# A change to a kernel

A Trainium2 kernel in raw Bass. Each change is traced through the code before it is run; then its result is given, and at the end why.

## The inputs

The reference program's inputs, by name, type and shape:

~~~text
L0_attn_x: float32 [8, 256, 128]
L0_attn_Wq: float32 [128, 128]
L0_attn_Wk: float32 [128, 128]
L0_attn_Wv: float32 [128, 128]
L0_attn_norm_w: float32 [8, 16]
L0_attn_Wo: float32 [128, 128]
L0_attn_bo: float32 [128]
L0_attn_diff_weight: float32 []
L0_ffn_Wqkv: float32 [6, 128, 3072]
L0_ffn_q_scale: float32 [6, 64]
L0_ffn_k_scale: float32 [6, 64]
L0_ffn_Wo: float32 [6, 1024, 128]
L0_ffn_ln_g: float32 [6, 128]
L0_ffn_ln_b: float32 [6, 128]
L0_ffn_W1: float32 [6, 128, 682]
L0_ffn_b1: float32 [6, 682]
L0_ffn_W2: float32 [6, 341, 128]
L0_ffn_b2: float32 [6, 128]
L1_attn_Wk: float32 [128, 128]
L1_attn_Wq: float32 [128, 128]
L1_attn_Wo: float32 [128, 128]
L1_attn_bo: float32 [128]
L1_ffn_w_gate: int32 [384, 128]
L1_ffn_w_up: int32 [384, 128]
L1_ffn_w_down: int32 [128, 384]
~~~

## The kernel

This version passes the check below. Parts that the changes do not touch are left out, as marked.

~~~python
import numpy as np
from contextlib import ExitStack
import concourse.bass as bass
from concourse import mybir
P = 128
GROUPS, QUADS, WINDOWS, WIN = 2, 4, 8, 32
SEQS, TOKENS = GROUPS * QUADS, WINDOWS * WIN
TILES = GROUPS * WINDOWS
BATCH = 512
BATCHES = SEQS * TOKENS // BATCH
DEPTH, HEADS, DH = 6, 16, 64
PAIRS = HEADS // 2
INNER = HEADS * DH
FF = int(P * 4 * 2 / 3)
FFC = [128, 128, FF - 256]
QK_SCALE = 8.0
HID = 384
PASSES = 2
MASKED = -1e30
def shape_constants():
# ... lines 21 to 25 left out
    base = ((half + np.float32(0.4 * DH)) / np.float32(1.4 * DH)).astype(np.float64)
    power = (t.astype(np.float64) - TOKENS // 2) / (WIN // 2)
    scale = base[None, :] ** power[:, None]
    scale = np.concatenate([scale, scale], -1)
    sign = np.where(np.arange(DH) < DH // 2, -1.0, 1.0)[None, :]
    cos, sin = np.cos(freqs), np.sin(freqs) * sign
    tabs = np.stack([cos * scale, sin * scale, cos / scale, sin / scale])
    tabs = tabs.reshape(4, WINDOWS, 1, WIN, DH)
    tabs = np.broadcast_to(tabs, (4, WINDOWS, QUADS, WIN, DH))
    tabs = tabs.reshape(4, WINDOWS, P, DH).transpose(2, 0, 1, 3)
# ... lines 36 to 39 left out
    mask = np.stack([np.concatenate(x, 1) for x in ([own, none], [prev, own], [own, prev])], 1)
    return (np.ascontiguousarray(tabs, np.float32), np.ascontiguousarray(mask, np.float32),
            np.eye(P, dtype=np.float32))
def macaron(nc, x, w, cst, out, stop_after=99):
    fp32, bf16, i32 = mybir.dt.float32, mybir.dt.bfloat16, mybir.dt.int32
    ALU, ACT, AX = mybir.AluOpType, mybir.ActivationFunctionType, mybir.AxisListType
    with ExitStack() as ctx:
        ctx.enter_context(nc.allow_non_contiguous_dma(reason="a layer's vectors, one element a partition"))
        def sb(name, shape, dt=fp32):
            return ctx.enter_context(nc.sbuf_tensor(name, shape, dt))
        def sem(name):
# ... lines 51 to 57 stand in the diff
        mean_w = sb("mean_w", [P, P])
        mhalf = sb("mhalf", [P, 1])
        zero_bf = sb("zero_bf", [P, P], bf16)
        mask_bf = sb("mask_bf", [P, 3, DH], bf16)
        tabs = sb("tabs", [P, 4, WINDOWS, DH])
# ... lines 63 to 67 left out
        lnp = sb("lnp", [P, 3])
        qks = sb("qks", [P, 2, DH])
        rot = sb("rot", [P, 4, WINDOWS, DH])
        xst = sb("xst", [P, 2, P])
        sq = sb("sq", [P, 2, BATCH])
        t1 = sb("t1", [P, 2, 4, BATCH])
        t2 = sb("t2", [P, 2, BATCH])
# ... lines 75 to 98 stand in the diff
        pn_ring = t1f[:, 0:2, :].rearrange("p r (t k) -> p r t k", t=2)
        pnT = t1f[:, 2:4, :].rearrange("p r (t k) -> p r t k", t=2)
# ... lines 101 to 115 left out
        QB = [ctx.enter_context(nc.psum_tensor(f"QB{i}", [P, BATCH], fp32)) for i in range(2)]
        TB = [ctx.enter_context(nc.psum_tensor(f"TB{i}", [P, BATCH], fp32)) for i in range(2)]
        SB = [ctx.enter_context(nc.psum_tensor(f"SB{i}", [P, BATCH], fp32)) for i in range(2)]
        OB = [ctx.enter_context(nc.psum_tensor(f"OB{i}", [P, BATCH], fp32)) for i in range(2)]
        LNB = [QB[0], QB[1], TB[0], TB[1]]
        FFB = [SB[0], SB[1], OB[0], OB[1]]
# ... lines 122 to 130 stand in the diff
            a_on a_sq a_ss a_ve a_rs a_dg a_bc a_on2 a_y a_yt
            on_T on_ev out_st""".split()
        S = {n: sem(n) for n in names}
        def batch(b, t):
            g, h = divmod(b, 2)
            return t[:, g, 1 + 4 * h:5 + 4 * h, :].rearrange("p w c -> p (w c)")
# ... lines 137 to 141 left out
        def run(stack, attention, ffn):
# ... lines 143 to 145 left out
        DIFF = 0
        DHS = [16, 8]
        QS = [8.0 ** -0.5, float(P) ** -0.5]
        UNITS = [8, 16]
        ROWS = 16
# ... lines 151 to 158 left out
        CREDIT = 2
# ... lines 160 to 167 left out
        def _(sp):
            sp.sem_inc(S["vj_ld0"], 128)
            sp.sem_inc(S["vj_ld1"], 128)
# ... lines 171 to 174 left out
            for s, src in enumerate(natural(x)):
                g, j = divmod(s, QUADS)
                sp.dma_start(nat[32 * j:32 * j + 32, g * WINDOWS:(g + 1) * WINDOWS, :], src).then_inc(S["x_ld"], 16)
            for k, n in enumerate(("L0_attn_Wq", "L0_attn_Wk", "L0_attn_Wv", "L0_attn_Wo", "L1_attn_Wq", "L1_attn_Wk", "L1_attn_Wo")):
                sp.dma_start(wraw[:, k, :], w[n]).then_inc(S["raw_ld"], 16)
            for k, src in ((0, w["L0_attn_diff_weight"].unsqueeze(0).to_broadcast([P, 1])),
# ... lines 181 to 189 stand in the diff
                    sp.wait_ge(S["qkv_done"], G * 6)
                    sp.dma_start(wqkv[:, :], w["L0_ffn_Wqkv"][bass.ds(l, 1), :, :].rearrange("a p n -> p (a n)"),
                                 max_dma_last_dim=16384).then_inc(S["wqkv_ld"], 16)
                    sp.wait_ge(S["tab_done"], L * 4 + 4)
# ... lines 194 to 201 left out
                    for half in range(2):
                        o = half * FF
                        sp.dma_start(b1[:, 3 * half:3 * half + 2], w["L0_ffn_b1"][bass.ds(l, 1), o:o + 256].rearrange("a (m p) -> p (a m)", p=P)).then_inc(S["ff_ld"], 16)
                        sp.dma_start(b1[0:FFC[2], 3 * half + 2:3 * half + 3], w["L0_ffn_b1"][bass.ds(l, 1), o + 256:o + FF].rearrange("a p -> p a")).then_inc(S["ff_ld"], 16)
                    for k, n in enumerate(("L0_ffn_ln_g", "L0_ffn_ln_b", "L0_ffn_b2")):
                        sp.dma_start(lnp[:, k:k + 1], w[n][bass.ds(l, 1), :].rearrange("a p -> p a")).then_inc(S["ff_ld"], 16)
                    def spread(G, w_par, g):
# ... lines 209 to 220 stand in the diff
                sp.dma_start(dst, nat[32 * j:32 * j + 32, g * WINDOWS:(g + 1) * WINDOWS, :]).then_inc(S["out_st"], 16)
            sp.wait_ge(S["out_st"], 16 * SEQS)
        @block.gpsimd
        def _(gp):
            gp.memset(ones[:, :], 1.0).then_inc(S["cst_done"], 1)
            gp.wait_ge(S["cst_done"], 5)
            def power(N):
# ... lines 228 to 250 stand in the diff
                    with gp.Fori(0, SEQS) as q:
                        gp.wait_ge(S["a_ve"], q + 2)
                        gp.tensor_tensor(ars[:, :], ave[:, :], mhalf[:, 0:1].to_broadcast([P, 2]), ALU.pow).then_inc(S["a_rs"], 1)
            def ffn(q, N0, xb):
                power(N0)
            def stack(p, N0, xb):
                power(N0)
                with gp.Fori(0, DEPTH) as l:
                    G, L = tile0(p, l), layer0(p, l)
# ... lines 260 to 269 left out
                    with gp.Fori(0, WINDOWS) as v:
                        for g in range(2):
                            project(G + v * 2 + g, g)
                    power(ln_no(p, l))
# ... lines 274 to 280 stand in the diff
                pe.sem_inc(S[n], k)
            pe.wait_ge(S["cst_ld"], 48)
            pe.wait_ge(S["cst_done"], 5)
            pe.wait_ge(S["mask_done"], 1)
            pe.wait_ge(S["x_ld"], 16 * SEQS)
            def to_features():
                for b in range(BATCHES):
                    for t in range(4):
                        last = pe.transpose(LNB[b][:, P * t:P * t + P], nat[:, 4 * b + t, :], ident[:, :])
                    last.then_inc(S["xt_done"], 1)
            def norm(N, src, ready):
# ... lines 292 to 294 left out
                for b in range(BATCHES):
                    pe.wait_ge(S["ln_sqd"], N * BATCHES + b + 1)
                    for t in range(4):
                        last = pe.matmul(SB[0][:, 4 * b + t:4 * b + t + 1], sqd[:, b, P * t:P * t + P], mean_w[:, 0:1],
                                         start=(b == 0 and t == 0), stop=True, skip_group_check=True)
                    last.then_inc(S["ln_ss"], 1)
                for b in range(BATCHES):
                    pe.wait_ge(S["ln_dg"], N * TILES + 4 * b + 4)
                    pe.wait_ge(S["ln_cen"], N * BATCHES + b + 1)
                    pe.matmul(LNB[b][:, :], ones[:, :], sqd[:, b, :], start=True, stop=True).then_inc(S["ln_bc"], 1)
# ... lines 305 to 402 stand in the diff
                def up(b):
                    pe.wait_ge(S["ln_out"], L * BATCHES + b + 1)
# ... lines 405 to 410 left out
                def down(b):
# ... lines 412 to 415 left out
                    for c in range(3):
                        last = pe.matmul(TB[b % 2][:, :], w2[0:FFC[c], c, :], hh[0:FFC[c], b % 2, c, :],
# ... lines 418 to 428 left out
            def ffn(q, N0, xb):
# ... lines 430 to 437 left out
                L = PASSES * DEPTH + q
# ... lines 439 to 533 left out
            def stack(p, N0, xb):
                norm(N0, lambda b: batch(b, X), x_ready(xb))
                with pe.Fori(0, DEPTH) as l:
                    G, L, N = tile0(p, l), layer0(p, l), ln_no(p, l)
# ... lines 538 to 553 left out
            def to_tokens():
                for b in range(BATCHES):
                    pe.wait_ge(S["x_done"], X_TOTAL)
                    for t in range(4):
                        last = pe.transpose(LNB[b][:, P * t:P * t + P], batch(b, X)[:, P * t:P * t + P], ident[:, :])
# ... lines 559 to 561 left out
        def _(act):
# ... lines 563 to 570 stand in the diff
            for n, k in (("aqk_ev", 4), ("ae_done", ROWS), ("at_ev", UNITS[0]), ("a_sq", 1)):
                act.sem_inc(S[n], k)
# ... lines 573 to 579 left out
            def stage(G, wx, g):
                act.wait_ge(S["qkv_done"], (G - 1) * 6)
                yt = Y[:, g, bass.ds(wx, 2), :].rearrange("p a (j i) -> p a j i", i=WIN)
                xt = xst[:, g, :].rearrange("p (a j i) -> p a j i", a=1, i=WIN)
# ... lines 584 to 640 stand in the diff
                K = L * (BATCHES * 3) + CREDIT
# ... lines 642 to 645 left out
            def attention(kind, N0, xb):
                squares(N0)
                units = UNITS[kind]
                with act.Fori(0, SEQS) as s:
# ... lines 650 to 657 left out
                    for i in range(ROWS + 3):
                        if i < ROWS:
# ... lines 660 to 666 left out
                            for t in range(2):
                                last = act.activation(pe_ring[:, i % 4, t, :], LNB[i % 4][:, TOKENS * t:TOKENS * t + TOKENS], ACT.Exp,
# ... lines 669 to 674 left out
                    if kind == DIFF:
                        act.wait_ge(S["a_on"], Q + 1)
                        act.activation(osq, OB[0][:, 0:TOKENS], ACT.Square).then_inc(S["a_sq"], 1)
            def stack(p, N0, xb):
                squares(N0)
# ... lines 680 to 695 stand in the diff
                    for i in range(3 * BATCHES):
# ... lines 697 to 702 left out
            for b in range(BATCHES):
                act.wait_ge(S["on_T"], b + 1)
                act.activation(nat[:, 4 * b:4 * b + 4, :].rearrange("p t e -> p (t e)"), LNB[b][:, :], ACT.Copy).then_inc(S["on_ev"], 1)
        @block.vector
        def _(dve):
# ... lines 708 to 720 stand in the diff
            dve.tensor_copy(mask_bf[:, :, :].rearrange("p a b -> p (a b)"), xs[:, 3, 0:3 * DH]).then_inc(S["mask_done"], 1)
            dve.tensor_copy(ident_bf[:, :], ident[:, :]).then_inc(S["cst_done"], 1)
# ... lines 723 to 734 stand in the diff
                    ready(b)
                    dve.tensor_tensor(cen[:, b, :], src(b), LNB[b][:, :], ALU.subtract).then_inc(S["ln_cen"], 1)
# ... lines 737 to 749 left out
                if affine:
# ... lines 751 to 806 stand in the diff
                return lambda b: dve.wait_ge(S["x_done"], xb)
            def ffn(q, N0, xb):
# ... lines 809 to 816 left out
                L = PASSES * DEPTH + q
# ... lines 818 to 881 left out
                            dve.tensor_scalar(drc[:, 1, i, :], drc[:, 0, i, :], vec[:, 1:2], None, ALU.mult).then_inc(S["ad_done"], 1)
# ... lines 883 to 891 left out
                            dve.tensor_reduce(nm[:, i, :], LNB[i % 4][:, :].rearrange("p (t k) -> p t k", t=2), AX.X, ALU.max, negate=True).then_inc(S["am_done"], 1)
# ... lines 893 to 913 left out
            def stack(p, N0, xb):
                norm(N0, lambda b: batch(b, X), x_ready(xb), lambda b: batch(b, Y), None, "y_ready")
                with dve.Fori(0, DEPTH) as l:
# ... lines 917 to 934 stand in the diff
                        dve.tensor_copy(dst[0:64], own[0:64]).then_inc(S["xs_done"], 1)
                        dve.tensor_copy(dst[64:P, :, :, 1:WIN], own[64:P, :, :, 0:WIN - 1]).then_inc(S["xs_done"], 1)
                        dve.tensor_copy(dst[64:P, :, :, 0:1], bef[64:P, :, :, WIN - 1:WIN]).then_inc(S["xs_done"], 1)
# ... lines 938 to 940 left out
                    norm(N, lambda b: xs[:, b, :], staged, lambda b: cen[:, b, :],
                         lambda b: L * BATCHES + b + 1, None)
# ... lines 943 to 949 stand in the diff
                        dve.wait_ge(S["gelu_done"], K + i + 1)
# ... lines 951 to 989 left out
~~~

## The check

Each version is built for the chip and then run in the instruction-level simulator with its race detector on. The run must end, and the outputs must be finite and agree with the reference within bounds. A version can fail by a data race, a semaphore race, a deadlock, NaN or inf, wrong values, a read of memory that it has not written, or a refusal by the build. The simulator fills memory that was never written with NaN and refuses most reads of bytes that still belong to an earlier tile. The race detector takes semaphore waits and drains, with what follows from them, as order. Queue order serves between TensorE's matmuls and transposes, except in the row-tile case below; on another engine it does not order a compute instruction's write after an earlier compute instruction's read, whatever the distance. It also counts as data races, when nothing orders them, two engines on one PSUM bank and 32-partition quadrant, reads included; two matmuls from different row tiles of one tiling mode into one bank and quadrant; and two Pool instructions in which different Q7 cores both read or both write the same 16 partitions, the cores being counted from each operand's start partition. A wait on an engine's compute instruction covers its earlier compute instructions. Most reads of SBUF or PSUM bytes last written under another tensor's name are refused, padding included.

## Change 1, to the kernel above

~~~diff
--- before.py
+++ after.py
@@ -51,7 +51,6 @@
             return ctx.enter_context(nc.semaphore(name))
         X = sb("X", [P, GROUPS, WINDOWS + 1, P])
         Y = sb("Y", [P, GROUPS, WINDOWS + 1, P])
-        Y2 = sb("Y2", [P, GROUPS, WINDOWS + 1, P])
         ident = sb("ident", [P, P])
         ident_bf = sb("ident_bf", [P, P], bf16)
         ones = sb("ones", [P, P])
@@ -75,24 +74,24 @@
         ss = sb("ss", [P, 2, 32])
         rn = sb("rn", [P, 2, 2, 32])
         qT = sb("qT", [P, PAIRS, P])
-        kT = [sb(f"kT{g}", [P, PAIRS, QUADS, 2, WIN]) for g in range(2)]
-        mx = sb("mx", [P, 2, 2, PAIRS])
+        kT = [sb(f"kT{g}", [P, PAIRS, QUADS, 2, 2, WIN]) for g in range(2)]
+        mx = sb("mx", [P, 2, HEADS])
         pr = sb("pr", [P, 2, PAIRS, 2, DH])
         sm = sb("sm", [P, 2, HEADS])
         rs = sb("rs", [P, 2, HEADS])
         pT = sb("pT", [P, PAIRS, P])
-        vs = sb("vs", [P, 2, 2, BATCH])
-        vj = [sb(f"vj{g}", [P, QUADS, BATCH]) for g in range(2)]
+        vj = [sb(f"vj{g}", [P, QUADS, 2, BATCH]) for g in range(2)]
         osb = sb("osb", [P, PAIRS, 2, DH])
         oT = sb("oT", [P, PAIRS, 2, P])
         xs = sb("xs", [P, BATCHES, BATCH])
+        vs = xs[:, :, :].rearrange("p (g a) n -> p g a n", g=2)
         cen = sb("cen", [P, BATCHES, BATCH])
         sqd = sb("sqd", [P, BATCHES, BATCH])
         ve = sb("ve", [P, TILES])
         rstd = sb("rstd", [P, TILES])
         wraw = sb("wraw", [P, 7, P])
-        iraw = sb("iraw", [P, 3, HID], i32)
-        wi = sb("wi", [P, 3, HID])
+        iraw = tabs[:, :, :, :].rearrange("p a w d -> p (a w d)")[:, 0:3 * HID].rearrange("p (m n) -> p m n", m=3).bitcast(i32)
+        wi = vj[0][:, :, :, :].rearrange("p j a n -> p (j a n)")[:, 0:3 * HID].rearrange("p (m n) -> p m n", m=3)
         vec = sb("vec", [P, 8])
         t1f = t1[:, :, :, :].rearrange("p g c n -> p (g c) n")
         pe_ring = pr[:, :, :, :, :].rearrange("p g m a k -> p (g m a k)").rearrange("p (r t k) -> p r t k", r=4, k=TOKENS)
@@ -122,9 +121,9 @@
         names = """cst_ld cst_done mask_done ln_xn x_ld xt_done xt_ev
             ln_mean ln_cen ln_sqd ln_ss ln_ve ln_rs ln_dg ln_bc ln_out
             wqkv_ld wo_ld ff_ld qs_ld tab_done xst_done
-            qkv_done sq_done ss_done rot_done add_done nrm_max nrm_pow qk_done v_done vj_ld0 vj_ld1
+            qkv_done sq_done ss_done rot_done add_done nrm_max nrm_pow qn_done kn_done v_done vj_ld0 vj_ld1
             qkt_done qkt_ev sc_done mx_done sub_done exp_done sum_done rs_done
-            pt_done pt_ev pv_done on_done ot_done ot_ev y_done y2_done
+            pt_done pt_ev pv_done on_done ot_done ot_ev y_done y_add
             xs_done h_done gelu_done hm_done f_done y_ready x_done
             raw_ld int_ld vec_done wt_done wt_ev wdup_done wi_cv wi_done wi_ev n_out
             ys_done aqk_done aqk_ev av_done av_ev as_done am_done ae_done ac_done ad_done an_half an_done at_done at_ev apv_done
@@ -181,9 +180,6 @@
                            (3, w["L0_attn_norm_w"].rearrange("h (d o) -> (h d) o", o=1)),
                            (4, w["L0_attn_bo"].rearrange("(p o) -> p o", o=1)), (6, w["L1_attn_bo"].rearrange("(p o) -> p o", o=1))):
                 sp.dma_start(vec[:, k:k + 1], src).then_inc(S["raw_ld"], 16)
-            for k, n in enumerate(("L1_ffn_w_gate", "L1_ffn_w_up")):
-                sp.dma_start(iraw[:, k, :].rearrange("p (c d) -> p c d", d=P), w[n].rearrange("(c p) d -> p c d", p=P)).then_inc(S["int_ld"], 16)
-            sp.dma_start(iraw[:, 2, :], w["L1_ffn_w_down"]).then_inc(S["int_ld"], 16)
             def stack(p, N0, xb):
                 with sp.Fori(0, DEPTH) as l:
                     G, L = tile0(p, l), layer0(p, l)
@@ -209,12 +205,17 @@
                         sp.wait_ge(S["v_done"], G * 2 + 2)
                         for j in range(QUADS):
                             for h2 in range(2):
-                                sp.dma_start(vj[g][64 * h2 + 32 * w_par:64 * h2 + 32 * w_par + 32, j, :],
+                                sp.dma_start(vj[g][64 * h2 + 32 * w_par:64 * h2 + 32 * w_par + 32, j, h2, :],
                                              vs[32 * j:32 * j + 32, g, h2, :]).then_inc(S[f"vj_ld{g}"], 16)
                     with sp.Fori(0, WINDOWS // 2) as wp:
                         for k in range(4):
                             spread(G + wp * 4 + k, k // 2, k % 2)
             run(stack, lambda *a: None, lambda *a: None)
+            if stop_after > 3:
+                sp.wait_ge(S["tab_done"], 4 * DEPTH * PASSES + 4)
+                for k, n in enumerate(("L1_ffn_w_gate", "L1_ffn_w_up")):
+                    sp.dma_start(iraw[:, k, :].rearrange("p (c d) -> p c d", d=P), w[n].rearrange("(c p) d -> p c d", p=P)).then_inc(S["int_ld"], 16)
+                sp.dma_start(iraw[:, 2, :], w["L1_ffn_w_down"]).then_inc(S["int_ld"], 16)
             sp.wait_ge(S["on_ev"], 4)
             for s, dst in enumerate(natural(out)):
                 g, j = divmod(s, QUADS)
@@ -228,23 +229,27 @@
                 gp.wait_ge(S["ln_ve"], N + 1)
                 gp.tensor_tensor(rstd[:, :], ve[:, :], mhalf[:, 0:1].to_broadcast([P, TILES]), ALU.pow).then_inc(S["ln_rs"], 1)
             def project(G, g):
-                for c in range(4):
-                    gp.wait_ge(S["rot_done"], G * 8 + 2 * c + 2)
-                    gp.tensor_tensor(t1[:, g, c, :], t1[:, g, c, :], t2[:, c % 2, :], ALU.add).then_inc(S["add_done"], 1)
-                gp.wait_ge(S["nrm_max"], G + 1)
-                gp.wait_ge(S["qk_done"], (G - 1) * 2)
-                gp.tensor_tensor(rn[:, g, 1, :], rn[:, g, 0, :], mhalf[:, 0:1].to_broadcast([P, 32]), ALU.pow).then_inc(S["nrm_pow"], 1)
-                gp.wait_ge(S["nrm_pow"], G + 1)
+                for k in range(2):
+                    for c in (2 * k, 2 * k + 1):
+                        gp.wait_ge(S["rot_done"], G * 8 + 2 * c + 2)
+                        gp.tensor_tensor(t1[:, g, c, :], t1[:, g, c, :], t2[:, c % 2, :], ALU.add).then_inc(S["add_done"], 1)
+                    gp.wait_ge(S["nrm_max"], G * 2 + k + 1)
+                    if k == 0:
+                        gp.wait_ge(S["qn_done"], G - 1)
+                    else:
+                        gp.wait_ge(S["kn_done"], G - 1)
+                    gp.tensor_tensor(rn[:, g, 1, 16 * k:16 * k + 16], rn[:, g, 0, 16 * k:16 * k + 16],
+                                     mhalf[:, 0:1].to_broadcast([P, 16]), ALU.pow).then_inc(S["nrm_pow"], 1)
+                gp.wait_ge(S["nrm_pow"], G * 2 + 2)
                 gp.wait_ge(S["add_done"], G * 4 + 4)
-                for k in range(2):
-                    t = t1[:, g, 2 * k:2 * k + 2, :].rearrange("p c (h d) -> p (c h) d", d=DH)
-                    r = rn[:, g, 1, 16 * k:16 * k + 16].unsqueeze(2).to_broadcast([P, 16, DH])
-                    gp.tensor_tensor(t, t, r, ALU.mult).then_inc(S["qk_done"], 1)
-            gp.sem_inc(S["nrm_pow"], CREDIT)
+                t = t1[:, g, 2:4, :].rearrange("p c (h d) -> p (c h) d", d=DH)
+                r = rn[:, g, 1, 16:32].unsqueeze(2).to_broadcast([P, 16, DH])
+                gp.tensor_tensor(t, t, r, ALU.mult).then_inc(S["kn_done"], 1)
+            gp.sem_inc(S["nrm_pow"], 2 * CREDIT)
             gp.sem_inc(S["tab_done"], 4)
             gp.sem_inc(S["a_rs"], 1)
             gp.sem_inc(S["add_done"], 4 * CREDIT)
-            gp.sem_inc(S["qk_done"], 2 * CREDIT)
+            gp.sem_inc(S["kn_done"], CREDIT)
             def attention(kind, N0, xb):
                 power(N0)
                 if kind == DIFF:
@@ -274,7 +279,7 @@
             run(stack, attention, ffn)
         @block.tensor
         def _(pe):
-            for n, k in (("qkv_done", 6), ("qkt_done", 4), ("sc_done", 1), ("pt_done", 2), ("pv_done", 1), ("ot_done", 2)):
+            for n, k in (("qkv_done", 6), ("qkt_done", 4), ("sc_done", 2), ("pt_done", 2), ("pv_done", 2), ("ot_done", 2)):
                 pe.sem_inc(S[n], k * CREDIT)
             for n, k in (("y_done", 1), ("aqk_done", 4), ("av_done", 1), ("as_done", ROWS), ("at_done", UNITS[0]), ("apv_done", 1),
                          ("a_ss", 1), ("a_bc", 1), ("a_y", 1)):
@@ -305,98 +310,101 @@
             def qkv(G, g, chunks):
                 for c in chunks:
                     if c < 2:
-                        pe.wait_ge(S["v_done"], G * 2 - 2 + c + 1)
+                        pe.wait_ge(S["v_done"], G * 2 - 1 + c)
                     else:
-                        pe.wait_ge(S["rot_done"], G * 8 + 2 * (c - 2) + 2)
+                        pe.wait_ge(S["rot_done"], G * 8 + 2 * c - 2)
                     pe.matmul(QB[c % 2][:, :], xst[:, g, :], wqkv[:, BATCH * c:BATCH * c + BATCH],
                               start=True, stop=True).then_inc(S["qkv_done"], 1)
+            def transposes(src, free, done):
+                for k in range(2):
+                    free(k)
+                    for m in range(4):
+                        last = pe.transpose(TB[k][:, P * m:P * m + P], src(4 * k + m), ident[:, :])
+                    last.then_inc(S[done], 1)
+            def q_transposes(G, g):
+                pe.wait_ge(S["qn_done"], G + 1)
+                transposes(lambda m: t1[:, g, m // 4, P * (m % 4):P * (m % 4) + P],
+                           lambda k: pe.wait_ge(S["pt_ev"], G * 2 - 1 + k), "qkt_done")
+            def k_transposes(G, g):
+                pe.wait_ge(S["kn_done"], G + 1)
+                transposes(lambda m: t1[:, g, 2 + m // 4, P * (m % 4):P * (m % 4) + P],
+                           lambda k: pe.wait_ge(S["qkt_ev"], G * 6 + k + 1), "qkt_done")
+            def scores(G, g, mask):
+                pe.wait_ge(S["sub_done"], G * 2)
+                for k in range(2):
+                    if k:
+                        pe.wait_ge(S["qkt_ev"], G * 6 + 6)
+                    pe.matmul(SB[k][:, :].rearrange("p (m k) -> p m k", k=DH), ident_bf[:, :],
+                              mask_bf[:, mask:mask + 1, :].to_broadcast([P, 8, DH]), start=True, stop=True)
+                for m in range(PAIRS):
+                    for j in range(QUADS):
+                        last = pe.matmul(SB[m // 4][32 * j:32 * j + 32, P * (m % 4):P * (m % 4) + P],
+                                         qT[:, m, 32 * j:32 * j + 32],
+                                         kT[g][:, m, j, :, :, :].rearrange("p a s k -> p (a s k)"),
+                                         start=False, stop=True, skip_group_check=True)
+                    if m % 4 == 3:
+                        last.then_inc(S["sc_done"], 1)
             def p_transposes(G, g):
-                pe.wait_ge(S["exp_done"], G + 1)
-                for b in range(2):
-                    if b == 0:
-                        pe.wait_ge(S["ot_ev"], G * 2)
-                    for m in range(4):
-                        mm = 4 * b + m
-                        last = pe.transpose(TB[b][:, P * m:P * m + P],
-                                            pr[:, g, mm, :, :].rearrange("p a b -> p (a b)"), ident[:, :])
-                    last.then_inc(S["pt_done"], 1)
-            def o_transposes(G):
-                pe.wait_ge(S["on_done"], G * 2 + 2)
-                for b in range(2):
-                    for m in range(4):
-                        mm = 4 * b + m
-                        last = pe.transpose(TB[b][:, P * m:P * m + P],
-                                            osb[:, mm, :, :].rearrange("p a b -> p (a b)"), ident[:, :])
-                    last.then_inc(S["ot_done"], 1)
+                def free(k):
+                    pe.wait_ge(S["exp_done"], G * 2 + k + 1)
+                    pe.wait_ge(S["ot_ev"], G * 2 - 1 + k)
+                transposes(lambda m: pr[:, g, m, :, :].rearrange("p a b -> p (a b)"), free, "pt_done")
+            def values(G, g, v_no, y_no):
+                pe.wait_ge(S["y_add"], y_no)
+                pe.wait_ge(S["on_done"], G * 2)
+                pe.wait_ge(S[f"vj_ld{g}"], v_no * 128)
+                pe.wait_ge(S["pt_ev"], G * 2 + 2)
+                for m in range(PAIRS):
+                    for j in range(QUADS):
+                        last = pe.matmul(OB[m // 4][32 * j:32 * j + 32, P * (m % 4):P * (m % 4) + P],
+                                         pT[:, m, 32 * j:32 * j + 32], vj[g][:, j, :, DH * m:DH * m + DH],
+                                         start=True, stop=True, skip_group_check=True)
+                    if m % 4 == 3:
+                        last.then_inc(S["pv_done"], 1)
+            def o_transposes(G, b):
+                def free(k):
+                    pe.wait_ge(S["on_done"], G * 2 + k + 1)
+                    if b:
+                        pe.wait_ge(S["qkt_ev"], G * 6 + 10 + 2 * k)
+                transposes(lambda m: osb[:, m, :, :].rearrange("p a b -> p (a b)"), free, "ot_done")
             def output(G):
                 pe.wait_ge(S["ot_ev"], G * 2 + 2)
                 for m in range(PAIRS):
                     last = pe.matmul(OB[0][:, 0:2 * P], wo[:, m, :], oT[:, m, :, :].rearrange("p g c -> p (g c)"),
                                      start=(m == 0), stop=(m == PAIRS - 1))
                 last.then_inc(S["y_done"], 1)
-            def qk_transposes(G, g):
-                for b in range(4):
-                    pe.wait_ge(S["qk_done"], G * 2 + 1 + b // 2)
-                    if b >= 2:
-                        pe.wait_ge(S["qkt_ev"], G * 4 + b - 1)
-                    for m in range(4):
-                        last = pe.transpose(TB[b % 2][:, P * m:P * m + P], t1[:, g, b, P * m:P * m + P], ident[:, :])
-                    last.then_inc(S["qkt_done"], 1)
-            def scores(G, g, mask):
-                pe.wait_ge(S["sub_done"], G * 2)
-                for h2 in range(2):
-                    if h2:
-                        pe.wait_ge(S["qkt_ev"], G * 4 + 4)
-                    pe.matmul(SB[h2][:, :].rearrange("p (m k) -> p m k", k=DH), ident_bf[:, :],
-                              mask_bf[:, mask:mask + 1, :].to_broadcast([P, PAIRS, DH]),
-                              start=True, stop=True)
-                for m in range(PAIRS):
-                    for h2 in range(2):
-                        for j in range(QUADS):
-                            last = pe.matmul(SB[h2][32 * j:32 * j + 32, DH * m:DH * m + DH],
-                                             qT[64 * h2:64 * h2 + 64, m, 32 * j:32 * j + 32],
-                                             kT[g][64 * h2:64 * h2 + 64, m, j, :, :].rearrange("p s k -> p (s k)"),
-                                             start=False, stop=True, skip_group_check=True)
-                last.then_inc(S["sc_done"], 1)
-            def attend(G0, n, base, first, run=None):
-                a, b, c = run or (True, True, True)
+            def attend(G0, n, base, first, parts=(True, True, True)):
+                a, b, c = parts
                 g = n % 2
                 G = base + n
                 if a:
                     if n == 0 and first:
                         pe.wait_ge(S["wqkv_ld"], G0[1] * 16 + 16)
                     pe.wait_ge(S["xst_done"], G * 3 + 3)
-                    qkv(G, g, range(0, 3))
+                    qkv(G, g, (0, 1))
+                if b:
+                    q_transposes(G - 1, 1 - g)
                 if c:
-                    p_transposes(G - 2, g)
+                    values(G - 2, g, G0[2] + (n - 2) // 2 + 2, G0[2] + (n - 2 - g) // 2 + 1)
+                if b:
+                    k_transposes(G - 1, 1 - g)
                 if a:
-                    qkv(G, g, range(3, 6))
+                    qkv(G, g, (2,))
                 if c:
-                    pe.wait_ge(S["y2_done"], G0[2] + (n - 2 - g) // 2 + 1)
-                    pe.wait_ge(S["pt_ev"], (G - 2) * 2 + 2)
-                    pe.wait_ge(S[f"vj_ld{g}"], (G0[2] + ((n - 2) // 2 + 2)) * 128)
-                    pe.wait_ge(S["on_done"], (G - 2) * 2)
-                    for h2 in range(2):
-                        pe.matmul(OB[h2][:, 0:DH], zero_bf[:, :], zero_bf[:, 0:DH], start=True, stop=True)
-                    for m in range(PAIRS):
-                        for h2 in range(2):
-                            for j in range(QUADS):
-                                last = pe.matmul(OB[h2][32 * j:32 * j + 32, DH * m:DH * m + DH],
-                                                 pT[64 * h2:64 * h2 + 64, m, 32 * j:32 * j + 32],
-                                                 vj[g][64 * h2:64 * h2 + 64, j, DH * m:DH * m + DH],
-                                                 start=False, stop=True, skip_group_check=True)
-                    last.then_inc(S["pv_done"], 1)
+                    o_transposes(G - 2, b)
+                if a:
+                    qkv(G, g, (3,))
                 if b:
-                    qk_transposes(G - 1, 1 - g)
-                    w_ = (n - 1) // 2
-                    mask = 0 if (first and n - 1 < 2) else (1 if w_ % 2 else 2)
+                    mask = 0 if (first and n - 1 < 2) else (1 if (n - 1) // 2 % 2 else 2)
                     scores(G - 1, 1 - g, mask)
-                if c:
-                    o_transposes(G - 2)
-                    if g == 1:
-                        if n == 3 and first:
-                            pe.wait_ge(S["wo_ld"], G0[1] * 16 + 16)
-                        output(G - 2)
+                if c and g == 1:
+                    if n == 3 and first:
+                        pe.wait_ge(S["wo_ld"], G0[1] * 16 + 16)
+                    output(G - 2)
+                if a:
+                    qkv(G, g, (4, 5))
+                if b:
+                    p_transposes(G - 1, 1 - g)
             def feed_forward(p, L, N):
                 pe.wait_ge(S["ff_ld"], (L + 1) * 160)
                 K = L * (BATCHES * 3) + CREDIT
@@ -563,8 +571,8 @@
             act.sem_inc(S["sq_done"], 4 * CREDIT)
             act.sem_inc(S["xst_done"], 3 * CREDIT)
             act.sem_inc(S["v_done"], 2 * CREDIT)
-            act.sem_inc(S["qkt_ev"], 4 * CREDIT)
-            act.sem_inc(S["exp_done"], CREDIT)
+            act.sem_inc(S["qkt_ev"], 6 * CREDIT)
+            act.sem_inc(S["exp_done"], 2 * CREDIT)
             act.sem_inc(S["pt_ev"], 2 * CREDIT)
             act.sem_inc(S["ot_ev"], 2 * CREDIT)
             act.sem_inc(S["gelu_done"], CREDIT)
@@ -584,57 +592,58 @@
                 act.activation(xt[0:64], yt[0:64, 1:2], ACT.Copy).then_inc(S["xst_done"], 1)
                 act.activation(xt[64:P, :, :, 1:WIN], yt[64:P, 1:2, :, 0:WIN - 1], ACT.Copy).then_inc(S["xst_done"], 1)
                 act.activation(xt[64:P, :, :, 0:1], yt[64:P, 0:1, :, WIN - 1:WIN], ACT.Copy).then_inc(S["xst_done"], 1)
-            def softmax_exp(G, g):
-                act.wait_ge(S["sub_done"], G * 2 + 2)
-                t = pr[:, g, :, :, :].rearrange("p m a k -> p (m a k)")
-                act.activation(t, t, ACT.Exp, scale=QK_SCALE).then_inc(S["exp_done"], 1)
-            def attend(base, n, w0, run=(True, True, True)):
-                a, b, c = run
+            def attend(base, n, w0, y_no, parts=(True, True, True)):
+                a, b, c = parts
                 g, G = n % 2, base + n
-                if a and n == 0:
-                    stage(G, w0, 0)
-                if a and n < 3:
-                    stage(G + 1, w0 + (n + 1) // 2, 1 - g)
-                if c:
-                    softmax_exp(G - 2, g)
                 def square(c4):
                     act.wait_ge(S["qkv_done"], G * 6 + c4 + 1)
                     act.wait_ge(S["ss_done"], G * 4 + c4 - 1)
                     act.activation(sq[:, c4 % 2, :], QB[c4 % 2][:, :], ACT.Square).then_inc(S["sq_done"], 1)
                 if a:
-                    for c4 in range(3):
-                        square(c4)
+                    if n == 0:
+                        stage(G, w0, 0)
+                    square(0)
+                    square(1)
+                    if n < 3:
+                        stage(G + 1, w0 + (n + 1) // 2, 1 - g)
+                if b:
+                    slot = ((n - 1) // 2) % 2
+                    act.wait_ge(S["sc_done"], (G - 1) * 2)
+                    for k in range(4):
+                        act.wait_ge(S["qkt_done"], (G - 1) * 4 + k + 1)
+                        if k < 2:
+                            act.activation(qT[:, 4 * k:4 * k + 4, :], TB[k][:, :].rearrange("p (m q) -> p m q", m=4), ACT.Copy).then_inc(S["qkt_ev"], 1)
+                        else:
+                            for h2 in range(2):
+                                r = slice(64 * h2, 64 * h2 + 64)
+                                act.activation(kT[1 - g][r, 4 * k - 8:4 * k - 4, :, h2, slot, :],
+                                               TB[k % 2][r, :].rearrange("p (m j q) -> p m j q", m=4, q=WIN), ACT.Copy).then_inc(S["qkt_ev"], 1)
+                if a:
+                    square(2)
                 if c:
-                    act.wait_ge(S["pv_done"], G - 2)
+                    act.wait_ge(S["y_done"], y_no + 1)
                     for k in range(2):
-                        act.wait_ge(S["pt_done"], (G - 2) * 2 + k + 1)
-                        act.activation(pT[:, 4 * k:4 * k + 4, :].rearrange("p m q -> p (m q)"), TB[k][:, :], ACT.Copy).then_inc(S["pt_ev"], 1)
+                        act.wait_ge(S["ot_done"], (G - 2) * 2 + k + 1)
+                        act.activation(oT[:, 4 * k:4 * k + 4, g, :], TB[k][:, :].rearrange("p (m q) -> p m q", m=4), ACT.Copy).then_inc(S["ot_ev"], 1)
                 if a:
                     square(3)
-                    act.wait_ge(S[f"vj_ld{g}"], (ynow[0] + 2) * 128)
-                    act.wait_ge(S["pv_done"], G - 1)
+                    act.wait_ge(S[f"vj_ld{g}"], (y_no + 2) * 128)
+                    act.wait_ge(S["pv_done"], G * 2 - 2)
                     for k in range(2):
                         act.wait_ge(S["qkv_done"], G * 6 + 5 + k)
                         act.activation(vs[:, g, :, 256 * k:256 * k + 256].rearrange("p a (m d) -> p m a d", d=DH),
                                        QB[k][:, :].rearrange("p (m a d) -> p m a d", a=2, d=DH), ACT.Copy).then_inc(S["v_done"], 1)
                 if b:
-                    slot = ((n - 1) // 2) % 2
-                    act.wait_ge(S["sc_done"], G - 1)
-                    for k in range(4):
-                        act.wait_ge(S["qkt_done"], (G - 1) * 4 + k + 1)
-                        if k < 2:
-                            dst = qT[:, 4 * k:4 * k + 4, :]
-                            src = TB[k % 2][:, :].rearrange("p (m q) -> p m q", m=4)
-                        else:
-                            dst = kT[1 - g][:, 4 * k - 8:4 * k - 4, :, slot, :]
-                            src = TB[k % 2][:, :].rearrange("p (m j q) -> p m j q", m=4, q=WIN)
-                        act.activation(dst, src, ACT.Copy).then_inc(S["qkt_ev"], 1)
-                if c:
-                    act.wait_ge(S["y_done"], ynow[0] + 1)
                     for k in range(2):
-                        act.wait_ge(S["ot_done"], (G - 2) * 2 + k + 1)
-                        act.activation(oT[:, 4 * k:4 * k + 4, g, :], TB[k][:, :].rearrange("p (m q) -> p m q", m=4), ACT.Copy).then_inc(S["ot_ev"], 1)
-            ynow = [None]
+                        act.wait_ge(S["sub_done"], (G - 1) * 2 + k + 1)
+                        t = pr[:, 1 - g, 4 * k:4 * k + 4, :, :].rearrange("p m a k -> p (m a k)")
+                        act.activation(t, t, ACT.Exp, scale=QK_SCALE).then_inc(S["exp_done"], 1)
+                    act.wait_ge(S["pv_done"], G * 2 - 2)
+                    for k in range(2):
+                        act.wait_ge(S["pt_done"], (G - 1) * 2 + k + 1)
+                        act.activation(pT[:, 4 * k:4 * k + 4, :].rearrange("p m q -> p (m q)"), TB[k][:, :], ACT.Copy).then_inc(S["pt_ev"], 1)
+                    if n == 3:
+                        pass
             def ffn(q, N0, xb):
                 squares(N0)
                 L = PASSES * DEPTH + q
@@ -680,16 +689,14 @@
                 with act.Fori(0, DEPTH) as l:
                     G, L, N = tile0(p, l), layer0(p, l), ln_no(p, l)
                     act.wait_ge(S["y_ready"], (L + p + 1) * BATCHES)
+                    W = L * WINDOWS
                     for n in range(4):
-                        ynow[0] = L * WINDOWS + (n - 2) // 2
-                        attend(G, n, 0, (True, n >= 1, n >= 2))
+                        attend(G, n, 0, W + (n - 2) // 2, (True, n >= 1, n >= 2))
                     with act.Fori(1, WINDOWS // 2) as v:
                         for n in range(4):
-                            ynow[0] = L * WINDOWS + v * 2 + (n - 2) // 2
-                            attend(G + v * 4, n, v * 2)
+                            attend(G + v * 4, n, v * 2, W + v * 2 + (n - 2) // 2)
                     for n in range(2):
-                        ynow[0] = L * WINDOWS + WINDOWS + (n - 2) // 2
-                        attend(G + TILES, n, 0, (False, n == 0, True))
+                        attend(G + TILES, n, 0, W + WINDOWS + (n - 2) // 2, (False, n == 0, True))
                     squares(N)
                     K = L * (BATCHES * 3) + CREDIT
                     act.wait_ge(S["ff_ld"], (L + 1) * 160)
@@ -708,13 +715,14 @@
             dve.sem_inc(S["rot_done"], 8 * CREDIT)
             dve.sem_inc(S["ss_done"], 4 * CREDIT)
             dve.sem_inc(S["mx_done"], 2 * CREDIT)
-            dve.sem_inc(S["nrm_max"], CREDIT)
+            dve.sem_inc(S["nrm_max"], 2 * CREDIT)
+            dve.sem_inc(S["qn_done"], CREDIT)
             dve.sem_inc(S["sub_done"], 2 * CREDIT)
             dve.sem_inc(S["sum_done"], CREDIT)
             dve.sem_inc(S["rs_done"], CREDIT)
             dve.sem_inc(S["on_done"], 2 * CREDIT)
             dve.sem_inc(S["hm_done"], CREDIT)
-            for n, k in (("y2_done", 1), ("ys_done", 1), ("av_ev", 1), ("am_done", ROWS), ("ac_done", ROWS), ("ad_done", UNITS[0]),
+            for n, k in (("y_add", 1), ("ys_done", 1), ("av_ev", 1), ("am_done", ROWS), ("ac_done", ROWS), ("ad_done", UNITS[0]),
                          ("an_half", UNITS[0]), ("an_done", UNITS[0]), ("a_on", 1), ("a_ve", 1), ("a_dg", 2), ("a_on2", 1), ("a_yt", 1)):
                 dve.sem_inc(S[n], k)
             dve.wait_ge(S["cst_ld"], 48)
@@ -723,12 +731,10 @@
             dve.memset(mean_w[:, :], 1.0 / P).then_inc(S["cst_done"], 1)
             dve.memset(mhalf[:, :], -0.5).then_inc(S["cst_done"], 1)
             dve.memset(zero_bf[:, :], 0.0)
-            dve.memset(kT[0][:, :, :, 1, :], 0.0)
-            dve.memset(kT[1][:, :, :, 1, :], 0.0)
-            dve.memset(vj[0][:, :, :], 0.0)
-            dve.memset(vj[1][:, :, :], 0.0)
-            dve.memset(Y[:, :, 0, :], 0.0)
-            dve.memset(Y2[:, :, 0, :], 0.0).then_inc(S["cst_done"], 1)
+            for g in range(2):
+                dve.memset(kT[g][:, :, :, :, :, :], 0.0)
+                dve.memset(vj[g][:, :, :, :], 0.0)
+            dve.memset(Y[:, :, 0, :], 0.0).then_inc(S["cst_done"], 1)
             def norm(N, src, ready, dst, affine, done):
                 for b in range(BATCHES):
                     dve.wait_ge(S["ln_mean"], N * BATCHES + b + 1)
@@ -751,56 +757,69 @@
                     for b in range(BATCHES):
                         dve.wait_ge(S["ln_xn"], affine(b))
                         dve.tensor_scalar(dst(b), dst(b), lnp[:, 0:1], lnp[:, 1:2], ALU.mult, ALU.add).then_inc(S["ln_out"], 1)
-            def attend(base, n, L, mrun, ybase, run=(True, True)):
-                a, c = run
+            def attend(base, n, w_a, w_c, y_no, parts=(True, True, True)):
+                a, b, c = parts
                 g, G = n % 2, base + n
+                def rotate(c4):
+                    k = 2 * (c4 // 2)
+                    dve.wait_ge(S["sq_done"], G * 4 + c4 + 1)
+                    dve.wait_ge(S["add_done"], G * 4 + c4 - 1)
+                    q = QB[c4 % 2][:, :].rearrange("p (h t d) -> p h t d", t=2, d=DH // 2)
+                    cos = rot[:, k, bass.ds(w_a, 1), :]
+                    sin = rot[:, k + 1, bass.ds(w_a, 1), :]
+                    dve.tensor_tensor(t1[:, g, c4, :].rearrange("p (h d) -> p h d", d=DH), QB[c4 % 2][:, :].rearrange("p (h d) -> p h d", d=DH),
+                                      cos.to_broadcast([P, 8, DH]), ALU.mult).then_inc(S["rot_done"], 1)
+                    dve.tensor_tensor(t2[:, c4 % 2, :].rearrange("p (h t d) -> p h t d", t=2, d=DH // 2), q[:, :, ::-1, :],
+                                      sin.rearrange("p w (t d) -> p w t d", t=2).to_broadcast([P, 8, 2, DH // 2]),
+                                      ALU.mult).then_inc(S["rot_done"], 1)
+                    dve.tensor_reduce(ss[:, g, 8 * c4:8 * c4 + 8], sq[:, c4 % 2, :].rearrange("p (h d) -> p h d", d=DH),
+                                      AX.X, ALU.add).then_inc(S["ss_done"], 1)
+                def guard(k):
+                    dve.wait_ge(S["ss_done"], G * 4 + 2 * k + 2)
+                    dve.wait_ge(S["nrm_pow"], G * 2 - 2)
+                    dve.tensor_scalar(rn[:, g, 0, 16 * k:16 * k + 16], ss[:, g, 16 * k:16 * k + 16], 1e-24, None, ALU.max).then_inc(S["nrm_max"], 1)
+                if a:
+                    dve.wait_ge(S["qkt_done"], G * 4 - 4)
+                    rotate(0)
+                    rotate(1)
+                    guard(0)
                 if c:
                     Gc = G - 2
-                    dve.wait_ge(S["sc_done"], Gc + 1)
-                    dve.wait_ge(S["pt_done"], (Gc - 1) * 2)
-                    for h2 in range(2):
-                        s = SB[h2][:, :].rearrange("p (m k) -> p m k", k=DH)
-                        dve.tensor_reduce(mx[:, g, h2, :], s, AX.X, ALU.max).then_inc(S["mx_done"], 1)
-                    for h2 in range(2):
-                        s = SB[h2][:, :].rearrange("p (m k) -> p m k", k=DH)
-                        dve.wait_ge(S["mx_done"], Gc * 2 + h2 + 1)
-                        dve.tensor_tensor(pr[:, g, :, h2, :], s, mx[:, g, h2, :].unsqueeze(2).to_broadcast([P, PAIRS, DH]),
-                                          ALU.subtract).then_inc(S["sub_done"], 1)
+                    dve.wait_ge(S["rs_done"], Gc + 1)
+                    dve.wait_ge(S["ot_done"], Gc * 2)
+                    for k in range(2):
+                        dve.wait_ge(S["pv_done"], Gc * 2 + k + 1)
+                        dve.tensor_tensor(osb[:, 4 * k:4 * k + 4, :, :].rearrange("p m a d -> p (m a) d"),
+                                          OB[k][:, :].rearrange("p (h d) -> p h d", d=DH),
+                                          rs[:, g, 8 * k:8 * k + 8].unsqueeze(2).to_broadcast([P, 8, DH]), ALU.mult).then_inc(S["on_done"], 1)
                 if a:
-                    w_ = mrun
-                    dve.wait_ge(S["qkt_done"], (G - 1) * 4)
-                    for c4 in range(4):
-                        k = 2 * (c4 // 2)
-                        dve.wait_ge(S["sq_done"], G * 4 + c4 + 1)
-                        dve.wait_ge(S["add_done"], G * 4 + c4 - 1)
-                        q = QB[c4 % 2][:, :].rearrange("p (h t d) -> p h t d", t=2, d=DH // 2)
-                        cos = rot[:, k, bass.ds(w_, 1), :]
-                        sin = rot[:, k + 1, bass.ds(w_, 1), :]
-                        dve.tensor_tensor(t1[:, g, c4, :].rearrange("p (h d) -> p h d", d=DH), QB[c4 % 2][:, :].rearrange("p (h d) -> p h d", d=DH),
-                                          cos.to_broadcast([P, 8, DH]), ALU.mult).then_inc(S["rot_done"], 1)
-                        dve.tensor_tensor(t2[:, c4 % 2, :].rearrange("p (h t d) -> p h t d", t=2, d=DH // 2), q[:, :, ::-1, :],
-                                          sin.rearrange("p w (t d) -> p w t d", t=2).to_broadcast([P, 8, 2, DH // 2]),
-                                          ALU.mult).then_inc(S["rot_done"], 1)
-                        dve.tensor_reduce(ss[:, g, 8 * c4:8 * c4 + 8], sq[:, c4 % 2, :].rearrange("p (h d) -> p h d", d=DH),
-                                          AX.X, ALU.add).then_inc(S["ss_done"], 1)
-                    dve.wait_ge(S["ss_done"], G * 4 + 4)
-                    dve.tensor_scalar(rn[:, g, 0, :], ss[:, g, :], 1e-24, None, ALU.max).then_inc(S["nrm_max"], 1)
-                if c:
-                    dve.wait_ge(S["exp_done"], Gc + 1)
-                    dve.tensor_reduce(sm[:, g, :].rearrange("p (m a) -> p m a", a=2), pr[:, g, :, :, :], AX.X, ALU.add).then_inc(S["sum_done"], 1)
-                    dve.wait_ge(S["sum_done"], Gc + 1)
-                    dve.reciprocal(rs[:, g, :], sm[:, g, :]).then_inc(S["rs_done"], 1)
-                    dve.wait_ge(S["rs_done"], Gc + 1)
-                    dve.wait_ge(S["pv_done"], Gc + 1)
-                    dve.wait_ge(S["ot_done"], Gc * 2)
-                    for h2 in range(2):
-                        r = rs[:, g, :].rearrange("p (m a) -> p m a", a=2)[:, :, h2:h2 + 1].to_broadcast([P, PAIRS, DH])
-                        dve.tensor_tensor(osb[:, :, h2, :], OB[h2][:, :].rearrange("p (m d) -> p m d", d=DH), r, ALU.mult).then_inc(S["on_done"], 1)
-                    if g == 1:
-                        wx, ycount = ybase
-                        dve.wait_ge(S["y_done"], ycount + 2)
-                        dve.tensor_tensor(Y2[:, :, bass.ds(wx + 1, 1), :], OB[0][:, 0:2 * P].rearrange("p (g w c) -> p g w c", g=2, w=1),
-                                          Y[:, :, bass.ds(wx + 1, 1), :], ALU.add).then_inc(S["y2_done"], 1)
+                    rotate(2)
+                    rotate(3)
+                    guard(1)
+                    dve.wait_ge(S["nrm_pow"], G * 2 + 1)
+                    dve.wait_ge(S["add_done"], G * 4 + 2)
+                    t = t1[:, g, 0:2, :].rearrange("p c (h d) -> p (c h) d", d=DH)
+                    dve.tensor_tensor(t, t, rn[:, g, 1, 0:16].unsqueeze(2).to_broadcast([P, 16, DH]), ALU.mult).then_inc(S["qn_done"], 1)
+                if b:
+                    Gb, gb = G - 1, 1 - g
+                    dve.wait_ge(S["pt_done"], (Gb - 1) * 2)
+                    for k in range(2):
+                        dve.wait_ge(S["sc_done"], Gb * 2 + k + 1)
+                        dve.tensor_reduce(mx[:, gb, 8 * k:8 * k + 8], SB[k][:, :].rearrange("p (h k) -> p h k", k=DH), AX.X, ALU.max).then_inc(S["mx_done"], 1)
+                    for k in range(2):
+                        dve.wait_ge(S["mx_done"], Gb * 2 + k + 1)
+                        dve.tensor_tensor(pr[:, gb, 4 * k:4 * k + 4, :, :].rearrange("p m a k -> p (m a) k"),
+                                          SB[k][:, :].rearrange("p (h k) -> p h k", k=DH),
+                                          mx[:, gb, 8 * k:8 * k + 8].unsqueeze(2).to_broadcast([P, 8, DH]), ALU.subtract).then_inc(S["sub_done"], 1)
+                if c and g == 1:
+                    dve.wait_ge(S["y_done"], y_no + 2)
+                    y = Y[:, :, bass.ds(w_c + 1, 1), :]
+                    dve.tensor_tensor(y, OB[0][:, 0:2 * P].rearrange("p (g w c) -> p g w c", g=2, w=1), y, ALU.add).then_inc(S["y_add"], 1)
+                if b:
+                    dve.wait_ge(S["exp_done"], Gb * 2 + 2)
+                    dve.tensor_reduce(sm[:, gb, :], pr[:, gb, :, :, :].rearrange("p m a k -> p (m a) k"), AX.X, ALU.add).then_inc(S["sum_done"], 1)
+                    dve.wait_ge(S["sum_done"], Gb + 1)
+                    dve.reciprocal(rs[:, gb, :], sm[:, gb, :]).then_inc(S["rs_done"], 1)
             def x_ready(xb):
                 if xb == 0:
                     return lambda b: dve.wait_ge(S["xt_ev"], b + 1)
@@ -917,18 +936,19 @@
                     G, L, N = tile0(p, l), layer0(p, l), ln_no(p, l)
                     dve.wait_ge(S["tab_done"], L * 4 + 8)
                     dve.wait_ge(S["y_ready"], (L + p + 1) * BATCHES)
+                    W = L * WINDOWS
                     for n in range(4):
-                        attend(G, n, L, n // 2, ((n - 2) // 2, L * WINDOWS + (n - 2) // 2), (True, n >= 2))
+                        attend(G, n, n // 2, (n - 2) // 2, W + (n - 2) // 2, (True, n >= 1, n >= 2))
                     with dve.Fori(1, WINDOWS // 2) as v:
                         for n in range(4):
-                            wy = v * 2 + (n - 2) // 2
-                            attend(G + v * 4, n, L, v * 2 + n // 2, (wy, L * WINDOWS + wy))
+                            wc = v * 2 + (n - 2) // 2
+                            attend(G + v * 4, n, v * 2 + n // 2, wc, W + wc)
                     for n in range(2):
-                        attend(G + TILES, n, L, 0, (WINDOWS - 1, L * WINDOWS + WINDOWS - 1), (False, True))
-                    dve.wait_ge(S["y2_done"], L * WINDOWS + (WINDOWS + 1))
+                        attend(G + TILES, n, 0, WINDOWS - 1, W + (WINDOWS - 1), (False, n == 0, True))
+                    dve.wait_ge(S["y_add"], L * WINDOWS + (WINDOWS + 1))
                     for b in range(BATCHES):
                         gg, h = divmod(b, 2)
-                        src = Y2[:, gg, :, :].rearrange("p w (j i) -> p w j i", i=WIN)
+                        src = Y[:, gg, :, :].rearrange("p w (j i) -> p w j i", i=WIN)
                         own = src[:, 1 + 4 * h:5 + 4 * h]
                         bef = src[:, 4 * h:4 * h + 4]
                         dst = xs[:, b, :].rearrange("p (w j i) -> p w j i", j=QUADS, i=WIN)
@@ -943,7 +963,7 @@
                     K = L * (BATCHES * 3) + CREDIT
                     def join(b):
                         dve.wait_ge(S["f_done"], L * BATCHES + b + 1)
-                        dve.scalar_tensor_tensor(batch(b, Y), TB[b % 2][:, :], lnp[:, 2:3], batch(b, Y2), ALU.add, ALU.add).then_inc(S["y_ready"], 1)
+                        dve.scalar_tensor_tensor(batch(b, Y), TB[b % 2][:, :], lnp[:, 2:3], batch(b, Y), ALU.add, ALU.add).then_inc(S["y_ready"], 1)
                     for i in range(3 * BATCHES):
                         b, c = divmod(i, 3)
                         dve.wait_ge(S["h_done"], L * (BATCHES * 6) + 2 * i + 2)
~~~

### Trace

**1. Hunks in order.**
- Buffers: `Y2` is gone. `kT[g]` becomes `[P,8,4,2,2,32]` and `vj[g]` becomes `[P,4,2,512]`. `vs` views `xs`, `iraw` views `tabs`, `wi` views `vj[0]`.
- Names: `qk_done` splits into `qn_done`/`kn_done`; `y2_done` becomes `y_add`.
- SP: int loads move after the stacks; `spread` writes column block `h2`.
- Pool: guard and power per half; only k is multiplied.
- PE: block-diagonal scores/values, new order over QB, TB, SB, OB.
- ACT, DVE: the same reorder, new counts, `Y` updated in place, join adds into `Y`.

**2. Space and views.** Per partition, `kT` grows by 16384 bytes and `vj` by 16384. Removed are 9216 (`Y2`), 8192 (`vs`), 4608 (`iraw`) and 4608 (`wi`). The net is +6144; the total cannot be formed. `iraw` needs 1152 of the 2048 elements of `tabs`; `wi` needs 1152 of 4096. Each view keeps its parent's name.

**3. Does the int load overwrite `tabs` too early?** SP waits `4*DEPTH*PASSES+4` = 52. Pool's credit is 4, and 12 layers of 4 give 52, the last table building. `ffn` uses `L = PASSES * DEPTH + q`, so its layer counts follow both stacks. The lines that convert into `wi` are left out; by those counts they belong after the stacks, when `vj[0]` is dead.

**4. Is the arithmetic right?** Transposed q gives pair m's 128 features on the partitions. ACT writes `kT[1 - g][r, ..., h2, slot, :]` with r the 64 rows of h2, and the memset leaves the other blocks zero. A 128-column product is therefore (head, slot, key), and the mask repeats 8 times per bank. `pr` flattened (a k) puts row 64a+32·slot+key into `pT`; `vj` has rows `64 * h2 + 32 * w_par`, block h2. Output columns are (a d), and `rs[8k:8k+8]` matches heads 8k to 8k+7. In window 0 of later layers the stale slot is finite and masked. `values` uses `start=True` everywhere; the Trainium skill's PSUM page says this clears bits, not data, and nothing accumulates there.

**5. Are the operands legal?** The `values` moving operand has free dims (2,64) against a flat 128 output; the counts agree at 128, under 512. The `kT` memset names five contiguous free dims; they are one run of 4096. Whether the builder merges them is not printed, and no printed line shows a refusal.

**6. Credits, first trips (G=2 first).** The credits fit a first tile of 2. `qkt_ev` credit is 12, six per tile; `pv_done` 4; `sc_done` 4; `exp_done` 4. At n=1, B=2: q transposes want `pt_ev` 3 and 4 (credit 4), scores want `sub_done` 4, p transposes want `ot_ev` 3 and 4. Pool wants `qn_done` 1, then 2, and the credit is 2. DVE wants `qkt_done` 4, then 8, and the credit is 8. All are met.

**7. TB.** Per iteration the order is q(B), k(B), o(C), p(B). k waits `G*6+k+1`, q's evacuations. o waits C·6+10 and C·6+12, which are B·6+4 and B·6+6: both half copies of each bank. p waits C's `ot_ev`; the next q waits `pt_ev`. In the tail at n=1 b is false, but `values` has waited `pt_ev` C·2+2. No bank has two users.

**8. QB, SB, OB.** Chunk 2 waits `rot_done` G·8+2, that is rotate(0), which itself waited square(0). Chunk 5 waits G·8+8. Chunks 0 and 1 wait the prior tile's value copies. Scores wait `sub_done` 2B, the prior tile. `output` writes OB[0] after `o_transposes` waited both `on_done`; later values wait `y_add`. With n=2 in the prologue that is W+1, and in the first loop trip at n=0 it is W+2, window 0's add. `pv_done` k=0 frees OB[0] for DVE while PE writes OB[1], a different bank.

**9. Does in-place `Y` lose the shifted input?** `stage` for window w reads Y slots w and w+1. DVE overwrites slot w_c+1 at tile 2w_c+3. Window w_c+1 owns tiles 2w_c+2 and 2w_c+3, and the latter is staged one iteration earlier, since `if n < 3` holds for even n. The order is carried: PE waited `xst_done` for tile 2w_c+3, then issued `output`, and DVE waits `y_done`. Stages running at the same time read slots w_c+2 and w_c+3 only. The last trip waits `y_done` W+9 = 1+W+8. The join comes after `f_done`, downstream of the `xs` copies from `Y`.

**10. `vs` over `xs`, and `vj` reuse.** DVE writes `xs` after the last `y_add`; the last values waited `vj_ld` (W+9)·128, so every spread has landed. ACT writes `vs` next layer after `y_ready`. Overwriting `vs` waits `(y_no + 2) * 128`: at n=0 that is W+1, all prior loads. `spread` prints no PE wait, so can it overwrite `vj` under a reader? `v_done` follows ACT's `pv_done` G·2-2, tile G-2 finished; that closes it.

**11. Same-engine reuse on DVE and Pool.** Rewriting `ss[g]` at G follows guard(1) of G-2: DVE waited `nrm_pow` 2G-1 at G-1, above 2G-2. `rn[g,0]` waits `nrm_pow` 2G-2. `rn[g,1]` waits `qn_done`/`kn_done` G-1, tile G-2. `mx` is covered through `exp_done`, `sm` through `rs_done`, `rs` through `ot_done`, `pr` through `pt_done` 2(Gb-1) and `sum_done`. `t2` waits the add two chunks back. Pool's final multiply waits both its power and its adds.

**12. Deadlock, middle trip.**
- ACT squares 0 and 1, then evacuates q, which frees PE's k transposes.
- DVE rotates 0 and 1, then needs `pv_done` of C, already issued by PE after q(B).
- PE's chunk 2 needs rotate 0; o(C) needs `on_done` and the k copies; chunk 3 follows.
- ACT's order is k copies, square 2, oT, square 3, matching PE.
- Chunks 4 and 5 need rotates 2 and 3, which DVE reaches after `osb`. ACT's v copies then precede exp, whose `sub_done` comes before DVE's `y_done` wait.
- p(B) comes last.

Every wait points backward, so no cycle forms. The constants total `cst_done` 5: one from Pool, four from DVE.

**13. Weighing.** No fault is found in the printed lines. The riskiest new access is the in-place `Y` add, closed by `pe.wait_ge(S["xst_done"], G * 3 + 3)` ahead of `y_done`. What remains open is a build refusal over the wide memset or the unseen lines. The forecast is a pass.

Verdict before the run: it passes the check (chance of passing: 80 in 100).

### Result

The version passed the check.

## Why change 1 passed

A near version failed with a data race:

~~~text
PsumBankConflict: PSUM bank conflict (core 0): DVE READ(QB0) and the earlier Activation READ(QB0) both use PSUM bank 0, partitions 0-31, and nothing orders them: the earlier instruction is Activation instruction #12 and engine DVE is only synchronized with Activation instructions through #11.
Prior Instruction I-5188 : ACT Activation wait:S[ss_done]>=R[Activation_tmp_5185] out=[dt.float32@sq_set:[[1024, 128], [1, 512]]] in=[dt.float32@QB0_set:[[512, 128], [1, 512]], 0, 1, 0] func=ActivationFunctionType.Square  update:S[sq_done]++1
[cut]
~~~

From that version to this one:

~~~diff
--- before.py
+++ after.py
@@ -313,5 +313,4 @@
                         pe.wait_ge(S["v_done"], G * 2 - 1 + c)
                     else:
-                        pe.wait_ge(S["sq_done"], G * 4 + c - 1)
                         pe.wait_ge(S["rot_done"], G * 8 + 2 * c - 2)
                     pe.matmul(QB[c % 2][:, :], xst[:, g, :], wqkv[:, BATCH * c:BATCH * c + BATCH],
@@ -363,8 +362,9 @@
                     if m % 4 == 3:
                         last.then_inc(S["pv_done"], 1)
-            def o_transposes(G):
+            def o_transposes(G, b):
                 def free(k):
                     pe.wait_ge(S["on_done"], G * 2 + k + 1)
-                    pe.wait_ge(S["qkt_ev"], G * 6 + 8 + 2 * k)
+                    if b:
+                        pe.wait_ge(S["qkt_ev"], G * 6 + 10 + 2 * k)
                 transposes(lambda m: osb[:, m, :, :].rearrange("p a b -> p (a b)"), free, "ot_done")
             def output(G):
@@ -392,5 +392,5 @@
                     qkv(G, g, (2,))
                 if c:
-                    o_transposes(G - 2)
+                    o_transposes(G - 2, b)
                 if a:
                     qkv(G, g, (3,))
@@ -763,5 +763,5 @@
                 def rotate(c4):
                     k = 2 * (c4 // 2)
-                    dve.wait_ge(S["qkv_done"], G * 6 + c4 + 1)
+                    dve.wait_ge(S["sq_done"], G * 4 + c4 + 1)
                     dve.wait_ge(S["add_done"], G * 4 + c4 - 1)
                     q = QB[c4 % 2][:, :].rearrange("p (h t d) -> p h t d", t=2, d=DH // 2)
@@ -773,5 +773,4 @@
                                       sin.rearrange("p w (t d) -> p w t d", t=2).to_broadcast([P, 8, 2, DH // 2]),
                                       ALU.mult).then_inc(S["rot_done"], 1)
-                    dve.wait_ge(S["sq_done"], G * 4 + c4 + 1)
                     dve.tensor_reduce(ss[:, g, 8 * c4:8 * c4 + 8], sq[:, c4 % 2, :].rearrange("p (h d) -> p h d", d=DH),
                                       AX.X, ALU.add).then_inc(S["ss_done"], 1)
~~~

The tightest place is `QB[c % 2]`. PE writes it, ACT's `square` reads it, and DVE's `rotate` reads it twice. `dve.wait_ge(S["sq_done"], G * 4 + c4 + 1)` now stands ahead of both multiplies. For the first tile, G = 2, `rotate(0)` waits 9 over a credit of 8, so `square(0)` has finished.

The near version opened `rotate` with `qkv_done` (13 over a credit of 12), which orders DVE behind the matmul only. Its `sq_done` wait stood just before the `tensor_reduce`, after both reads of QB. Hence "DVE READ(QB0) and the earlier Activation READ(QB0)". I-5188 is a Square out of QB0 into `sq`; the DVE read is likely one of the `rotate` multiplies, which the message does not name. The check states the rule, and the Trainium skill's PSUM page agrees: two engines on one bank and quadrant collide, reads included.

PE's own `sq_done` wait before chunks 2 to 5 could go. Chunk 2 waits `rot_done` 8G+2, which only `rotate(0)`, now after `square(0)`, can supply. Chunks 3 to 5 follow likewise.

On a chip. No chip run of this version is shown, and a pass in the simulator leaves that open.

The trace in hindsight. Step 8 decided it: "rotate(0), which itself waited square(0)" states the order that the near version made too late, after the reads of QB. It used the wait to free the bank for PE and did not name ACT and DVE reading together, though the same wait closes that.

No step that bears on the verdict is false; step 1 lists the guard under Pool, but `guard(k)` runs on DVE and Pool only waits `nrm_max` for it. The recount agrees on +6144 bytes, `tab_done` 52, `qkt_ev` B·6+4 and B·6+6, `y_done` W+9, and `cst_done` 5.

Step 3 rested on left-out conversion lines, and step 8's `y_add` W+2 on the left-out call that passes `G0`. The pass settles step 2's unformed space total, step 5's five-dim memset, and the step 13 doubt about a build refusal.

To carry over. When a reorder moves or drops semaphore waits around a PSUM bank that two engines only read, check that the second reader waits for the first reader's completion ahead of its first read, not merely for the matmul that filled the bank.
